# A change to a kernel

A Trainium2 kernel in Tile for eight cores. Each change is traced through the code before it is run; then its result is given, and at the end why.

## The inputs

From the reference program:

~~~python
kernel_name = 'mk_recurrent_d1_jaxref_r8_89405d'
_drawn_inputs = setup_float32
def setup_float32(seed: int=0):
    np.random.seed(seed)
    _w = jnp.asarray
    def _L0_attn_setup():
        import jax, jax.numpy as jnp
        import numpy as np
        D = 128
        H = 16
        DH = D // H
        key = jax.random.key(0)
        ks = jax.random.split(key, 7)
        s = 0.02
        return {'z': jax.random.normal(ks[0], (8, 128, D), dtype=jnp.float32), 'ln_w': jnp.ones((D,), dtype=jnp.float32), 'ln_b': jnp.zeros((D,), dtype=jnp.float32), 'W_qkv': jax.random.normal(ks[1], (D, 3 * D), dtype=jnp.float32) * s, 'b_qkv': jnp.zeros((3 * D,), dtype=jnp.float32), 'W_proj': jax.random.normal(ks[2], (D, D), dtype=jnp.float32) * s, 'b_proj': jnp.zeros((D,), dtype=jnp.float32)}
    _L0_attn_in = _L0_attn_setup()
    def _L0_ffn_setup():
        import jax, jax.numpy as jnp
        import numpy as np
        from jax import lax
        D = 128
        H = 512
        E = 8
        TOPK = 2
        key = jax.random.key(0)
        ks = jax.random.split(key, 7)
        s = 0.02
        return {'x': jax.random.normal(ks[0], (2, 256, D), dtype=jnp.float32), 'W1': jax.random.normal(ks[1], (E, D, H), dtype=jnp.float32) * s, 'b1': jnp.zeros((E, H), dtype=jnp.float32), 'W2': jax.random.normal(ks[2], (E, H, D), dtype=jnp.float32) * s, 'b2': jnp.zeros((E, D), dtype=jnp.float32), 'Wr': jax.random.normal(ks[3], (D, E), dtype=jnp.float32) * s, 'br': jnp.zeros((E,), dtype=jnp.float32)}
    _L0_ffn_in = _L0_ffn_setup()
    _d = {'L0_attn_z': _L0_attn_in['z'], 'L0_attn_ln_w': _L0_attn_in['ln_w'], 'L0_attn_ln_b': _L0_attn_in['ln_b'], 'L0_attn_W_qkv': _L0_attn_in['W_qkv'], 'L0_attn_b_qkv': _L0_attn_in['b_qkv'], 'L0_attn_W_proj': _L0_attn_in['W_proj'], 'L0_attn_b_proj': _L0_attn_in['b_proj'], 'L0_ffn_W1': _L0_ffn_in['W1'], 'L0_ffn_b1': _L0_ffn_in['b1'], 'L0_ffn_W2': _L0_ffn_in['W2'], 'L0_ffn_b2': _L0_ffn_in['b2'], 'L0_ffn_Wr': _L0_ffn_in['Wr'], 'L0_ffn_br': _L0_ffn_in['br']}
    _x0 = _d['L0_attn_z']
    _d['L0_attn_z'] = jax.random.normal(jax.random.fold_in(jax.random.key(0), 1), (4, 1024, 128), dtype=_x0.dtype)
    del _x0
    return _d
def setup_float32(seed=0):
    import zlib
    import numpy as np
    out = dict(_drawn_inputs(seed))
    spreads = {'L0_attn_ln_w': (1.0, 0.6),
     'L0_attn_ln_b': (0.0, 0.8),
     'L0_attn_b_qkv': (0.0, 0.8),
     'L0_attn_b_proj': (0.0, 0.8),
     'L0_ffn_b1': (0.0, 0.8),
     'L0_ffn_b2': (0.0, 0.1),
     'L0_ffn_br': (0.0, 0.1)}
    factors = {'L0_attn_W_qkv': 8.0, 'L0_attn_W_proj': 8.0, 'L0_ffn_W1': 2.961, 'L0_ffn_W2': 2.671}
    for name, (base, spread) in spreads.items():
        noise = np.random.default_rng([zlib.crc32(name.encode()), seed]).standard_normal(out[name].shape)
        drawn = base * np.exp(spread * noise) if base else spread * noise
        out[name] = jnp.asarray(drawn.astype(out[name].dtype))
    for name, factor in factors.items():
        out[name] = (out[name] * factor).astype(out[name].dtype)
    return out
def setup_inputs():
    return {k: jnp.asarray(v).astype(jnp.bfloat16) for k, v in setup_float32(0).items()}
~~~

## The kernel

This version passes the check below.

~~~python
import math
from contextlib import ExitStack
import concourse.bass as bass
import concourse.tile as tile
from concourse import mybir
from concourse.libnrt import (
    PhysicalAddress,
    get_dma_mask_from_physical,
    logical_to_physical_core_id,
)
FP32 = mybir.dt.float32
BF16 = mybir.dt.bfloat16
I32 = mybir.dt.int32
I16 = mybir.dt.int16
ACT = mybir.ActivationFunctionType
ALU = mybir.AluOpType
AX = mybir.AxisListType
P = 128
D = 128
H = 16
DH = 8
E = 8
HID = 512
EPS = 1e-5
LOG2E = 1.4426950408889634
QSCALE = 128.0 * LOG2E / math.sqrt(DH)
EXP_SCALE = math.log(2.0) / 128.0
EXP_STEPS = (0, 43, 85)
EXP_W = (331 / 1024, 259.5 / 1024, 206 / 1024)
EXP_BIAS = 127 * 128
DEN_LO = 1e-30
DEN_HI = 1e30
def input_shard_spec():
    return {"L0_attn_z": (("core_a", "core_b"), None, None)}
def kernel(tc, ins, outs):
    nc = tc.nc
    out = outs[0]
    z = ins["L0_attn_z"]
    ET = mybir.EngineType
    pid = nc.sync.partition_id()
    half = nc.sync.snap(pid % 2)
    off_own = half * 512
    off_oth = 512 - half * 512
    ctx = ExitStack()
    order_ctx = ExitStack()
    order_ctx.enter_context(tc.manual_schedule(engines={ET.PE, ET.Activation, ET.DVE, ET.Pool}))
    const = ctx.enter_context(tc.tile_pool(name="const", bufs=1))
    work = ctx.enter_context(tc.tile_pool(name="work", bufs=2))
    ptp = ctx.enter_context(tc.tile_pool(name="ptp", bufs=6))
    utp = ctx.enter_context(tc.tile_pool(name="utp", bufs=4))
    ywp = ctx.enter_context(tc.tile_pool(name="ywp", bufs=4))
    htp = ctx.enter_context(tc.tile_pool(name="htp", bufs=10))
    psS = ctx.enter_context(tc.tile_pool(name="psS", bufs=3, space=bass.MemoryType.PSUM))
    psA = ctx.enter_context(tc.tile_pool(name="psA", bufs=2, space=bass.MemoryType.PSUM))
    xall = const.tile([P, 8, D], BF16, name="xall")
    w1raw = const.tile([P, E, HID], BF16, name="w1raw")
    w1last = const.tile([P, E, HID], BF16, name="w1last")
    w1 = const.tile([P, E, HID], BF16, name="w1")
    w2 = const.tile([P, E, 4, D], BF16, name="w2")
    wqkv = const.tile([P, 3 * D], BF16, name="wqkv")
    wp = const.tile([P, D], BF16, name="wp")
    wr = const.tile([P, E], BF16, name="wr")
    b2 = const.tile([E, D], BF16, name="b2")
    lnw = const.tile([P, 1], BF16, name="lnw")
    lnb = const.tile([P, 1], BF16, name="lnb")
    bv = const.tile([P, 1], BF16, name="bv")
    bqk = const.tile([1, 2 * D], BF16, name="bqk")
    bpb = const.tile([P, D], BF16, name="bpb")
    brb = const.tile([P, E], BF16, name="brb")
    W1 = ins["L0_ffn_W1"]
    W2 = ins["L0_ffn_W2"]
    row = lambda ap: ap.rearrange("(o c) -> o c", o=1)
    col = lambda ap: ap.rearrange("(p o) -> p o", o=1)
    nc.sync.dma_start(out=xall[:, 0:4, :], in_=z[0, bass.ds(off_own, 512), :].rearrange("(p n) d -> p n d", n=4))
    nc.sync.dma_start(out=xall[:, 4:8, :], in_=z[0, bass.ds(off_oth, 512), :].rearrange("(p n) d -> p n d", n=4))
    def load_w1(eng, e0, e1):
        eng.dma_start(out=w1raw[:, e0:e1, :], in_=W1[e0:e1].rearrange("e d h -> d e h"))
        eng.dma_start(out=w1last[0:127, e0:e1, :],
                      in_=W1[e0:e1, 127, :].rearrange("(o e) h -> o e h", o=1).broadcast_to([127, e1 - e0, HID]))
    def load_w2(eng, e0, e1):
        eng.dma_start(out=w2[:, e0:e1], in_=W2[e0:e1].rearrange("e (p c) d -> p e c d", c=4))
    nc.scalar.preload_act_table(ACT.Sqrt)
    nc.scalar.dma_start(out=lnw[:], in_=col(ins["L0_attn_ln_w"]))
    nc.scalar.dma_start(out=lnb[:], in_=col(ins["L0_attn_ln_b"]))
    nc.scalar.dma_start(out=bqk[:], in_=row(ins["L0_attn_b_qkv"][0:2 * D]))
    load_w1(nc.sync, 0, 2)
    nc.sync.dma_start(out=w1[127:128], in_=ins["L0_ffn_b1"].rearrange("(o e) h -> o e h", o=1))
    nc.sync.dma_start(out=wqkv[:], in_=ins["L0_attn_W_qkv"][:, :])
    nc.sync.dma_start(out=wr[:], in_=ins["L0_ffn_Wr"][:, :])
    nc.sync.dma_start(out=brb[:], in_=row(ins["L0_ffn_br"]).broadcast_to([P, E]))
    load_w1(nc.sync, 2, 4)
    nc.sync.dma_start(out=b2[:], in_=ins["L0_ffn_b2"][:, :])
    load_w2(nc.sync, 0, 4)
    load_w1(nc.sync, 4, 6)
    load_w1(nc.sync, 6, 8)
    load_w2(nc.sync, 4, 8)
    nc.sync.dma_start(out=wp[:], in_=ins["L0_attn_W_proj"][:, :])
    nc.sync.dma_start(out=bv[:], in_=col(ins["L0_attn_b_qkv"][2 * D:3 * D]))
    nc.sync.dma_start(out=bpb[:], in_=row(ins["L0_attn_b_proj"]).broadcast_to([P, D]))
    def zeros(shape, name, eng=None):
        n = math.prod(shape[1:])
        t = const.tile([shape[0], n // 2], FP32, name=name)
        (eng or nc.gpsimd).memset(t[:], 0.0)
        return t[:].bitcast(BF16)
    warm = const.tile([P, 512], BF16, name="warm")
    nc.vector.memset(warm[:], 0.0)
    vaugs = [nc_v.rearrange("p (c h r) -> p c h r", c=8, h=H)
             for nc_v in [zeros([P, 8 * H * 32], "vaug0", nc.vector)]]
    ident = zeros([P, P], "ident")
    nc.gpsimd.affine_select(out=ident, in_=ident, compare_op=ALU.not_equal, fill=1.0,
                            base=0, pattern=[[-1, P]], channel_multiplier=1)
    xn = const.tile([P, 4, D], BF16, name="xn")
    nc.gpsimd.memset(xn[:, :, 127:128], 1.0)
    mhalf = const.tile([P, 4], FP32, name="mhalf")
    nc.gpsimd.memset(mhalf[:], -0.5)
    wqp = zeros([P, 512], "wqp").rearrange("p (g j r) -> p g j r", g=4, j=4)
    wkp = zeros([P, 512], "wkp").rearrange("p (g j r) -> p g j r", g=4, j=4)
    bqp = zeros([1, 512], "bqp").rearrange("p (g j r) -> p g j r", g=4, j=4)
    bkp = zeros([1, 512], "bkp").rearrange("p (g j r) -> p g j r", g=4, j=4)
    nc.gpsimd.memset(bkp[:, :, :, 8:9], 1.0)
    one = const.tile([1, 1], BF16, name="one")
    nc.gpsimd.memset(one[:], 1.0)
    onesb = const.tile([P, P], BF16, name="onesb")
    nc.gpsimd.memset(onesb[:], 1.0)
    sel = zeros([P, P], "sel")
    for j in range(4):
        nc.gpsimd.memset(sel[32 * j:32 * j + 8, 32 * j + 8:32 * j + 9], -0.5)
    qmask = const.tile([P, 2], FP32, name="qmask")
    nc.gpsimd.memset(qmask[:], 0.0)
    for j in range(4):
        nc.gpsimd.memset(qmask[32 * j:32 * j + 32, j % 2:j % 2 + 1], 1.0)
    sel18 = const.tile([P, 2, 9], BF16, name="sel18")
    idq = ident.rearrange("p (jj ci r) -> p jj ci r", jj=2, ci=2)
    nc.gpsimd.tensor_add(sel18[:], idq[:, :, 0, 0:9], idq[:, :, 1, 0:9])
    vaug = vaugs[0]
    for i in range(len(EXP_W)):
        vaugs.append(const.tile([P, 8, H, 9], BF16, name=f"vaug{i + 1}"))
    nc.gpsimd.memset(vaug[:, :, :, 8:9], 1.0)
    zp = const.tile([P, 8, D], BF16, name="zp")
    xnT = const.tile([P, 512], BF16, name="xnT")
    xT = const.tile([P, 512], BF16, name="xT")
    znT = const.tile([P, 1024], BF16, name="znT")
    lnw32 = const.tile([P, 2], FP32, name="lnw32")
    rst = const.tile([P, 2, 8], FP32, name="rst")
    mv = const.tile([P, 8, 2], FP32, name="mv")
    vv = const.tile([P, 2, 8], FP32, name="vv")
    mean = mv[:, :, 0]
    bn = const.tile([P, 8, 6], FP32, name="bn")
    sq = const.tile([P, 2, 4], FP32, name="sq")
    def stats(n0, n1):
        for n in range(n0, n1):
            nc.vector.bn_stats(out=bn[:, n, :], in_=xall[:, n, :])
    def aggr(n0, n1):
        for n in range(n0, n1):
            nc.vector.bn_aggr(out=mv[:, n, :], in_=bn[:, n, :])
        nc.vector.tensor_scalar(out=vv[:, 0, n0:n1], in0=mv[:, n0:n1, 1], scalar1=EPS, scalar2=None, op0=ALU.add)
        nc.vector.tensor_scalar(out=vv[:, 1, n0:n1], in0=mv[:, n0:n1, 1], scalar1=1.0 + EPS, scalar2=EPS * EPS,
                                op0=ALU.mult, op1=ALU.add)
    def w1_less_last(eng, e0, e1):
        eng.tensor_sub(w1[0:127, e0:e1, :], w1raw[0:127, e0:e1, :], w1last[0:127, e0:e1, :])
    def apply(n):
        nc.vector.tensor_scalar(out=zp[:, n, :], in0=xall[:, n, :], scalar1=mv[:, n, 0:1],
                                scalar2=rst[:, 1, n:n + 1], op0=ALU.subtract, op1=ALU.mult)
    def transpose4(src, n0):
        tp = psA.tile([P, 512], BF16, name="tp", tag="av")
        for n in range(4):
            nc.tensor.transpose(tp[:, n * P:(n + 1) * P], src[:, n0 + n, :], ident)
        return tp
    def warm_up(n):
        ps = psS.tile([P, 512], FP32, name="wps", tag="S")
        for _ in range(n):
            nc.tensor.matmul(ps[:], lhsT=warm[:, 0:P], rhs=warm[:], start=True, stop=True)
    warm_up(8)
    tpx = transpose4(xall, 0)
    warm_up(8)
    stats(0, 4)
    aggr(0, 4)
    nc.scalar.activation(sq[:], vv[:, :, 0:4], ACT.Sqrt)
    nc.scalar.preload_act_table(ACT.Gelu)
    stats(4, 6)
    nc.vector.reciprocal(rst[:, :, 0:4], sq[:])
    for n in range(4):
        nc.vector.tensor_scalar(
            out=xn[:, n, 0:127], in0=xall[:, n, 0:127], scalar1=mv[:, n, 0:1],
            scalar2=rst[:, 0, n:n + 1], op0=ALU.subtract, op1=ALU.mult)
    tp = psA.tile([P, 512], BF16, name="tp", tag="av")
    for n in range(4):
        nc.tensor.transpose(tp[:, n * P:(n + 1) * P], xn[:, n, :], ident)
    warm_up(3)
    w1_less_last(nc.vector, 0, 1)
    stats(6, 8)
    after = nc.vector.tensor_copy(xnT[:], tp[:])
    aggr(4, 8)
    pow_ = nc.gpsimd.tensor_tensor(out=rst[:, 1, 4:8], in0=vv[:, 1, 4:8], in1=mhalf[:], op=ALU.pow)
    bcol = const.tile([P, 8], FP32, name="bcol")
    swr = const.tile([P, E], FP32, name="swr")
    lg = const.tile([P, 4, E], FP32, name="lg")
    wts = const.tile([P, 4, E], FP32, name="wts")
    wtb = const.tile([P, 4, E], BF16, name="wtb")
    wT = const.tile([E, 512], BF16, name="wT")
    yacc = const.tile([P, 4, D], FP32, name="yacc")
    qp = const.tile([P, 4, 2, 512], BF16, name="qp")
    kp = const.tile([P, 4, 1024], BF16, name="kp")
    w1v = w1[:].rearrange("p e (h c) -> p e c h", c=4)
    def zn_half(hf):
        tp = transpose4(zp, hf * 4)
        nc.vector.tensor_scalar(out=znT[:, hf * 512:(hf + 1) * 512], in0=tp[:], scalar1=lnw32[:, 0:1],
                                scalar2=lnw32[:, 1:2], op0=ALU.mult, op1=ALU.add)
    def router():
        rps = psA.tile([P, 5, E], FP32, name="rps", tag="av")
        for n in range(4):
            nc.tensor.matmul(rps[:, n, :], lhsT=xT[:, n * P:(n + 1) * P], rhs=wr[:], start=True, stop=True)
        nc.tensor.matmul(rps[:, 4, :], lhsT=onesb[:], rhs=wr[:], start=True, stop=True)
        nc.vector.tensor_copy(swr[:], rps[:, 4, :])
        per_tok = lambda ap: ap.broadcast_to([P, 4, E])
        per_exp = lambda t: t[:].rearrange("p (o e) -> p o e", o=1).broadcast_to([P, 4, E])
        nc.vector.tensor_mul(lg[:], per_exp(swr), per_tok(mv[:, 0:4, 0:1]))
        nc.vector.tensor_sub(lg[:], rps[:, 0:4, :], lg[:])
        nc.vector.tensor_mul(lg[:], lg[:], per_tok(rst[:, 0, 0:4].rearrange("p (n o) -> p n o", o=1)))
        nc.vector.tensor_add(lg[:], lg[:], per_exp(brb))
        top8 = work.tile([P, 4, 8], FP32, name="top8", tag="top8")
        for n in range(4):
            nc.vector.max(out=top8[:, n, :], in_=lg[:, n, :])
        msk = work.tile([P, 4, E], FP32, name="msk", tag="msk")
        nc.vector.tensor_tensor(out=msk[:], in0=lg[:], in1=top8[:, :, 1:2].broadcast_to([P, 4, E]), op=ALU.is_ge)
        nc.vector.tensor_sub(lg[:], lg[:], top8[:, :, 0:1].broadcast_to([P, 4, E]))
        th = work.tile([P, 4, E], FP32, name="th", tag="th")
        nc.scalar.activation(th[:], lg[:], ACT.Tanh, scale=0.5)
        dn = work.tile([P, 4, E], FP32, name="dn", tag="dn")
        nc.vector.tensor_scalar(out=dn[:], in0=th[:], scalar1=-1.0, scalar2=1.0, op0=ALU.mult, op1=ALU.add)
        nc.vector.reciprocal(dn[:], dn[:])
        nc.vector.scalar_tensor_tensor(out=lg[:], in0=th[:], scalar=1.0, in1=dn[:], op0=ALU.add, op1=ALU.mult)
        nc.vector.tensor_mul(lg[:], lg[:], msk[:])
        rsum = work.tile([P, 4], FP32, name="rsum", tag="rsum")
        nc.vector.tensor_reduce(out=rsum[:], in_=lg[:], axis=AX.X, op=ALU.add)
        nc.vector.reciprocal(rsum[:], rsum[:])
        nc.vector.tensor_mul(wts[:], lg[:], rsum[:].rearrange("p (n o) -> p n o", o=1).broadcast_to([P, 4, E]))
        nc.vector.tensor_copy(wtb[:], wts[:])
    def b2_term():
        tp2 = psA.tile([E, 512], BF16, name="tp2", tag="av")
        for n in range(4):
            nc.tensor.transpose(tp2[:, n * P:(n + 1) * P], wtb[:, n, :], ident)
        nc.vector.tensor_copy(wT[:], tp2[:])
        yps = psA.tile([P, 4, D], FP32, name="yps", tag="av")
        for n in range(4):
            nc.tensor.matmul(yps[:, n, :], lhsT=wT[:, n * P:(n + 1) * P], rhs=b2[:], start=(n == 0), stop=True,
                             skip_group_check=True)
        nc.vector.tensor_copy(yacc[:], yps[:])
    def qk_bias():
        bcol_ps = psA.tile([P, 8], FP32, name="bcol_ps", tag="av")
        for i, (bp_) in enumerate((bqp, bkp)):
            for g in range(4):
                nc.tensor.matmul(bcol_ps[:, i * 4 + g:i * 4 + g + 1], lhsT=bp_[:, g].rearrange("p j r -> p (j r)"),
                                 rhs=one[:], start=True, stop=True)
        nc.vector.tensor_copy(bcol[:], bcol_ps[:])
    class Gelu:
        def __init__(self, e, cp, hts):
            self.e, self.cp, self.hts = e, cp, hts
            self.lag = 5 if e == 0 else 1
        def fill(self):
            self.ps = psS.tile([P, 1024], FP32, name="hp", tag="S")
            for ci in range(2):
                c = self.cp * 2 + ci
                sl = self.ps[:, ci * 512:(ci + 1) * 512]
                nc.tensor.matmul(sl, lhsT=w1v[:, self.e, c, :], rhs=xnT[:], start=True, stop=True)
        def act(self):
            ht = htp.tile([P, 1024], BF16, name="ht", tag="ht")
            nc.scalar.activation(ht[:], self.ps[:], ACT.Gelu)
            self.hts[self.cp] = ht
        def use(self):
            if self.cp == 0:
                return
            e, hts = self.e, self.hts
            yps = psA.tile([P, 4, D], FP32, name="yps", tag="av")
            for n in range(4):
                for c in range(4):
                    nc.tensor.matmul(yps[:, n, :],
                                     lhsT=hts[c // 2][:, (c % 2) * 512 + n * P:(c % 2) * 512 + (n + 1) * P],
                                     rhs=w2[:, e, c, :], start=(n == 0 and c == 0), stop=(c == 3),
                                     skip_group_check=True)
            yw = ywp.tile([P, 4, D], FP32, name="yw", tag="yw")
            nc.vector.tensor_mul(yw[:], yps[:], wts[:, :, e:e + 1].broadcast_to([P, 4, D]))
            nc.gpsimd.tensor_add(yacc[:], yacc[:], yw[:])
    class KJob:
        def __init__(self, g):
            self.g = g
        def fill(self):
            self.ps = psS.tile([P, 1024], FP32, name="kps", tag="S")
            for i in range(2):
                nc.tensor.matmul(self.ps[:, i * 512:(i + 1) * 512], lhsT=wkp[:, self.g].rearrange("p j r -> p (j r)"),
                                 rhs=znT[:, i * 512:(i + 1) * 512], start=True, stop=True)
        def act(self):
            nc.vector.tensor_scalar(out=kp[:, self.g, :], in0=self.ps[:], scalar1=bcol[:, 4 + self.g:5 + self.g],
                                    scalar2=None, op0=ALU.add)
        def use(self):
            pass
    class QJob:
        def __init__(self, g0):
            self.g0 = g0
        def fill(self):
            self.ps = psS.tile([P, 1024], FP32, name="qps", tag="S")
            for i in range(2):
                nc.tensor.matmul(self.ps[:, i * 512:(i + 1) * 512],
                                 lhsT=wqp[:, self.g0 + i].rearrange("p j r -> p (j r)"), rhs=znT[:, 0:512],
                                 start=True, stop=False, skip_group_check=True)
        def act(self):
            self.qs = []
            for i in range(2):
                g = self.g0 + i
                qs = work.tile([P, 512], BF16, name="qs", tag="qs")
                nc.scalar.activation(qs[:], self.ps[:, i * 512:(i + 1) * 512], ACT.Square, bias=bcol[:, g:g + 1])
                self.qs.append(qs)
        def post(self):
            for i in range(2):
                g = self.g0 + i
                sl = self.ps[:, i * 512:(i + 1) * 512]
                nc.tensor.matmul(sl, lhsT=sel, rhs=self.qs[i][:], start=False, stop=True, skip_group_check=True)
                qf = work.tile([P, 512], BF16, name="qf", tag="qf")
                nc.vector.tensor_scalar(out=qf[:], in0=sl, scalar1=bcol[:, g:g + 1], scalar2=QSCALE,
                                        op0=ALU.add, op1=ALU.mult)
                for hp in range(2):
                    nc.gpsimd.tensor_scalar(out=qp[:, g, hp, :], in0=qf[:], scalar1=qmask[:, hp:hp + 1], scalar2=1.0,
                                            op0=ALU.mult, op1=ALU.mult)
        def use(self):
            pass
    class VJob:
        def fill(self):
            self.ps = psS.tile([P, 1024], FP32, name="vps", tag="S")
            for c in range(8):
                nc.tensor.matmul(self.ps[:, c * P:(c + 1) * P], lhsT=znT[:, c * P:(c + 1) * P],
                                 rhs=wqkv[:, 256:384], start=(c % 4 == 0), stop=True, skip_group_check=True)
        def act(self):
            nc.vector.tensor_copy(vaug[:, :, :, 0:8], self.ps[:].rearrange("p (c h r) -> p c h r", c=8, h=H))
            for i, w in enumerate(EXP_W):
                nc.gpsimd.tensor_scalar(out=vaugs[i + 1][:], in0=vaug[:, :, :, 0:9], scalar1=w, scalar2=1.0,
                                        op0=ALU.mult, op1=ALU.mult)
        def use(self):
            pass
    class Att:
        def __init__(self, qt, rden):
            self.qt, self.rden = qt, rden
            self.av = {}
            self.left = {}
            self.ot = const.tile([P, 4, 2, 256], BF16, name="ot", tag="ot")
        def jobs(self, qb, on_dve=()):
            return [ExpJob(self, qb, g, cp, hp, (g * 8 + cp * 2 + hp) in on_dve)
                    for g in range(4) for cp in range(4) for hp in range(2)]
    class ExpJob:
        def __init__(self, att, qb, g, cp, hp, dve):
            self.att, self.qb, self.g, self.cp, self.hp, self.dve = att, qb, g, cp, hp, dve
            self.lag = 3 if dve else 0
        def fill(self):
            self.ps = psS.tile([P, 2, 2, 256], FP32, name="S", tag="S")
            for ci in range(2):
                c = self.cp * 2 + ci
                for jj in range(2):
                    r = 64 * jj
                    nc.tensor.matmul(self.ps[:, jj, ci, :], lhsT=kp[r:r + 64, self.g, c * P:(c + 1) * P],
                                     rhs=self.att.qt[r:r + 64, self.g, self.hp, self.qb * 256:(self.qb + 1) * 256],
                                     start=True, stop=True)
        def act(self):
            if self.dve:
                u = utp.tile([P, 3, 2, 2, 256], I16, name="u", tag="u")
                nc.vector.tensor_scalar(out=u[:, 0], in0=self.ps[:], scalar1=EXP_BIAS, scalar2=0.0, op0=ALU.add,
                                        op1=ALU.max)
                for i in range(1, 3):
                    nc.vector.tensor_scalar(out=u[:, i], in0=u[:, 0], scalar1=float(EXP_STEPS[i]), scalar2=None,
                                            op0=ALU.add)
                self.terms = [(vaugs[i + 1][:], u[:, i].bitcast(BF16)) for i in range(3)]
            else:
                pt = ptp.tile([P, 2, 2, 256], BF16, name="pt", tag="pt")
                nc.scalar.activation(pt[:], self.ps[:], ACT.Exp, scale=EXP_SCALE)
                self.terms = [(vaug, pt)]
        def use(self):
            att, cp, hp, g = self.att, self.cp, self.hp, self.g
            key = (self.qb, g)
            start = key not in att.av
            if start:
                att.av[key] = psA.tile([P, 2, 256], FP32, name="av", tag="av")
                att.left[key] = 8
            av = att.av[key]
            for t, (v, p) in enumerate(self.terms):
                for jj in range(2):
                    h = g * 4 + jj * 2 + hp
                    for ci in range(2):
                        r = 32 * (jj * 2 + ci)
                        nc.tensor.matmul(av[r:r + v.shape[-1], hp, :], lhsT=v[:, cp * 2 + ci, h, :], rhs=p[:, jj, ci, :],
                                         start=(start and t == 0), stop=True, skip_group_check=True)
            att.left[key] -= 1
            if att.left[key] == 0:
                if self.qb == 1 and g == 3:
                    nc.scalar.copy(att.ot[:, g, 0], av[:, 0])
                    nc.vector.tensor_copy(att.ot[:, g, 1], av[:, 1])
                else:
                    nc.vector.tensor_copy(att.ot[:, g], av[:])
    class SumJob:
        def __init__(self, att, qb):
            self.att, self.qb = att, qb
            self.started = False
        def alloc(self):
            self.ps = psS.tile([P, 2, H, 9], FP32, name="os", tag="S")
        def sums(self, gs):
            for n in range(2):
                for g in gs:
                    for hp in range(2):
                        nc.tensor.matmul(self.ps[:, n, g * 4 + hp:g * 4 + hp + 3:2, :],
                                         lhsT=self.att.ot[:, g, hp, n * P:(n + 1) * P],
                                         rhs=sel18[:].rearrange("p h r -> p (h r)"), start=not self.started, stop=True,
                                         skip_group_check=True)
                        self.started = True
        def fill(self):
            self.alloc()
            self.sums(range(4))
        def act(self):
            rd = self.att.rden
            n0 = self.qb * 2
            nc.vector.reciprocal(rd[:, n0:n0 + 2, :], self.ps[:, :, :, 8])
            self.on = work.tile([P, 2, D], BF16, name="on", tag="on")
            for n in range(2):
                nc.vector.tensor_tensor(out=self.on[:, n].rearrange("p (h r) -> p h r", h=H), in0=self.ps[:, n, :, 0:8],
                                        in1=rd[:, n0 + n].rearrange("p (h o) -> p h o", o=1).broadcast_to([P, H, 8]),
                                        op=ALU.mult)
        def use(self):
            pass
        def turn(self):
            self.tp = psA.tile([P, 256], BF16, name="tp", tag="av")
            self.onT = work.tile([P, 256], BF16, name="onT", tag="onT")
            for n in range(2):
                nc.tensor.transpose(self.tp[:, n * P:(n + 1) * P], self.on[:, n, :], ident)
        def project(self, eng):
            for n in range(2):
                sl = slice(n * P, (n + 1) * P)
                (nc.scalar.copy if eng == "act" else nc.vector.tensor_copy)(self.onT[:, sl], self.tp[:, sl])
            self.fps = psA.tile([P, 2, D], FP32, name="fps", tag="av")
            for n in range(2):
                nc.tensor.matmul(self.fps[:, n, :], lhsT=self.onT[:, n * P:(n + 1) * P], rhs=wp[:], start=(n == 0),
                                 stop=True, skip_group_check=True)
        def combine(self):
            tmp = work.tile([P, 2, D], FP32, name="tmp", tag="tmp")
            s = slice(self.qb * 2, self.qb * 2 + 2)
            nc.vector.tensor_mul(tmp[:], self.fps[:], gate[:, s])
            nc.vector.tensor_add(mine[:, s], tmp[:], base[:, s])
    def run(jobs):
        n = len(jobs)
        late = []
        for k in range(min(3, n)):
            jobs[k].fill()
        for k in range(0, n + 6, 2):
            for m in (k, k + 1):
                if m < n:
                    jobs[m].act()
                    late.append((m + getattr(jobs[m], "lag", 0), jobs[m]))
            for m in (k, k + 1):
                if m < n and hasattr(jobs[m], "post"):
                    jobs[m].post()
                if m + 3 < n:
                    jobs[m + 3].fill()
            for m, job in sorted((x for x in late if x[0] <= k), key=lambda x: getattr(x[1], "lag", 0)):
                job.use()
            late = [x for x in late if x[0] > k]
        assert not late
    class Do:
        def __init__(self, *fns, early=False):
            self.fns, self.early = fns, early
        def fill(self):
            pass
        def act(self):
            for f in self.fns if self.early else ():
                f()
        def use(self):
            for f in () if self.early else self.fns:
                f()
    crow = const.tile([P, D], FP32, name="crow")
    gate = const.tile([P, 4, D], FP32, name="gate")
    base = const.tile([P, 4, D], FP32, name="base")
    nm = const.tile([P, 4], FP32, name="nm")
    mine = const.tile([P, 4, D], BF16, name="mine")
    def make_crow():
        cps = psA.tile([P, D], FP32, name="cps", tag="av")
        nc.tensor.matmul(cps[:], lhsT=bv[:].broadcast_to([P, P]), rhs=wp[:], start=True, stop=True)
        nc.vector.tensor_add(crow[:], cps[:], bpb[:])
    def make_gate():
        nc.scalar.activation(gate[:], yacc[:], ACT.Tanh, scale=0.5)
        nc.gpsimd.tensor_scalar(out=gate[:], in0=gate[:], scalar1=0.5, scalar2=0.5, op0=ALU.mult, op1=ALU.add)
        ins = nc.gpsimd.tensor_mul(gate[:], gate[:], yacc[:])
        nc.vector.scalar_tensor_tensor(out=nm[:], in0=mv[:, 0:4, 0], scalar=-1.0, in1=rst[:, 0, 0:4], op0=ALU.mult,
                                       op1=ALU.mult)
        with tc.issue_after(ins.ins):
            for n in range(4):
                nc.gpsimd.tensor_scalar(out=base[:, n, :], in0=xall[:, n, :], scalar1=rst[:, 0, n:n + 1],
                                        scalar2=nm[:, n:n + 1], op0=ALU.mult, op1=ALU.add)
        nc.gpsimd.tensor_add(base[:], base[:], crow[:].rearrange("p (o d) -> p o d", o=1).broadcast_to([P, 4, D]))
        nc.gpsimd.tensor_mul(base[:], base[:], gate[:])
        nc.gpsimd.tensor_add(base[:], base[:], xall[:, 0:4, :])
    rden = const.tile([P, 4, H], FP32, name="rden")
    att = Att(qp, rden)
    gelus = [Gelu(e, cp, hts) for e, hts in enumerate([{} for _ in range(E)]) for cp in range(2)]
    def setup():
        with tc.issue_after(after.ins):
            setup_()
    def setup_():
        nc.vector.tensor_copy(lnw32[:, 0:1], lnw[:])
        nc.vector.tensor_copy(lnw32[:, 1:2], lnb[:])
        nc.gpsimd.tensor_copy(wqp[:, :, :, 0:8], wqkv[:, 0:128].rearrange("p (g j r) -> p g j r", g=4, j=4))
        nc.gpsimd.tensor_copy(wkp[:, :, :, 0:8], wqkv[:, 128:256].rearrange("p (g j r) -> p g j r", g=4, j=4))
        nc.gpsimd.tensor_copy(bqp[:, :, :, 0:8], bqk[:, 0:128].rearrange("p (g j r) -> p g j r", g=4, j=4))
        nc.gpsimd.tensor_copy(bkp[:, :, :, 0:8], bqk[:, 128:256].rearrange("p (g j r) -> p g j r", g=4, j=4))
    def zn0():
        with tc.issue_after(after.ins):
            zn0_()
    def zn1():
        with tc.issue_after(after.ins):
            zn1_()
    def head():
        with tc.issue_after(after.ins), tc.issue_after(pow_.ins):
            head_()
    def zn0_():
        for n in range(4):
            apply(n)
        zn_half(0)
    def zn1_():
        for n in range(4, 8):
            apply(n)
        zn_half(1)
        qk_bias()
    def head_():
        w1_less_last(nc.vector, 1, 2)
        nc.vector.tensor_copy(xT[:], tpx[:])
        router()
        w1_less_last(nc.vector, 2, 3)
        w1_less_last(nc.vector, 3, 4)
        setup()
        for e in range(4, E):
            w1_less_last(nc.gpsimd, e, e + 1)
    order = [gelus[0], Do(head, early=True), gelus[1], Do(zn0, early=True), gelus[2], Do(zn1, early=True), gelus[3], gelus[4],
             VJob(), Do(b2_term, early=True), gelus[5], KJob(0), gelus[6], gelus[7], QJob(0), gelus[8], gelus[9], KJob(1), gelus[10], KJob(2),
             gelus[11], QJob(2), gelus[12], gelus[13], KJob(3), gelus[14], gelus[15], Do(make_crow)]
    on_dve = [k for k in range(32) if k % 10 in (2, 5, 8)]
    e0 = att.jobs(0, on_dve)
    e1 = att.jobs(1, on_dve)
    s0 = SumJob(att, 0)
    s1 = SumJob(att, 1)
    exps = e0[:3] + [Do(make_gate)] + e0[3:]
    exps += e1[:8] + [s0] + e1[8:11] + [Do(s0.turn)] + e1[11:14] + [Do(lambda: s0.project("dve"))]
    exps += e1[14:15] + [Do(s0.combine)] + e1[15:30] + [Do(s1.alloc, lambda: s1.sums(range(3)))] + e1[30:]
    order_ctx.close()
    run(order)
    pe_ctx = ExitStack()
    pe_ctx.enter_context(tc.manual_schedule(engines={ET.PE}))
    run(exps)
    pe_ctx.close()
    s1.sums([3])
    s1.act()
    s1.turn()
    s1.project("act")
    ok = const.tile([P, 4 * H], FP32, name="ok")
    rsmall = rden[:].rearrange("p n h -> p (n h)")
    nbadp = const.tile([P, 1], FP32, name="nbadp")
    nc.vector.tensor_scalar(out=ok[:], in0=rsmall, scalar1=1.0 / DEN_HI, scalar2=None, op0=ALU.is_ge)
    nc.vector.scalar_tensor_tensor(out=ok[:], in0=rsmall, scalar=1.0 / DEN_LO, in1=ok[:], op0=ALU.is_le, op1=ALU.mult)
    nc.vector.tensor_reduce(out=nbadp[:], in_=ok[:], axis=AX.X, op=ALU.min)
    badb = const.tile([P, 1], BF16, name="badb")
    nc.vector.tensor_scalar(out=badb[:], in0=nbadp[:], scalar1=-1.0, scalar2=1.0, op0=ALU.mult, op1=ALU.add)
    bps = psS.tile([1, 1], FP32, name="bps", tag="S")
    nc.tensor.matmul(bps[:], lhsT=badb[:], rhs=onesb[:, 0:1], start=True, stop=True)
    s1.combine()
    badi = const.tile([1, 1], I32, name="badi")
    nc.vector.tensor_copy(badi[:], bps[:])
    nbad = nc.values_load(badi[:], engines=[ET.PE, ET.Activation, ET.DVE], min_val=0, max_val=P)
    with tc.If(nbad != 0):
        smax = const.tile([P, 4, 4, P], BF16, name="smax")
        qm = const.tile([P, 4, 2, 512], BF16, name="qm")
        rden2 = const.tile([P, 4, H], FP32, name="rden2")
        nc.vector.memset(smax[:], 0.0)
        nc.vector.memset(qm[:], 0.0)
        for n in range(4):
            for g in range(4):
                for j in range(4):
                    r = 32 * j
                    sp = psS.tile([P, 1024], FP32, name="sp", tag="S")
                    for i in range(2):
                        nc.tensor.matmul(sp[:, i * 512:(i + 1) * 512], lhsT=qp[r:r + 8, g, j % 2, n * P:(n + 1) * P],
                                         rhs=kp[r:r + 8, g, i * 512:(i + 1) * 512], start=True, stop=True)
                    mx = work.tile([P, 1], FP32, name="mx", tag="mx")
                    nc.vector.tensor_reduce(out=mx[:], in_=sp[:], axis=AX.X, op=ALU.max)
                    nc.vector.tensor_scalar(out=smax[:, n, g, r + 8:r + 9], in0=mx[:], scalar1=-1.0, scalar2=None,
                                            op0=ALU.mult)
        for g in range(4):
            tp = psA.tile([P, 512], BF16, name="tp", tag="av")
            for n in range(4):
                nc.tensor.transpose(tp[:, n * P:(n + 1) * P], smax[:, n, g, :], ident)
            for j in range(4):
                nc.vector.tensor_copy(qm[32 * j:32 * j + 32, g, j % 2], tp[32 * j:32 * j + 32])
                nc.vector.tensor_copy(qm[32 * j:32 * j + 8, g, j % 2], qp[32 * j:32 * j + 8, g, j % 2])
        att2 = Att(qm, rden2)
        for qb in range(2):
            run(att2.jobs(qb))
            s2 = SumJob(att2, qb)
            s2.fill()
            s2.act()
            s2.turn()
            s2.project("dve")
            s2.combine()
    every = [const.tile([P, 7, 2, D], BF16, name=f"every{i}") for i in range(2)]
    with tc.collective(replica_groups=[list(range(8))], shared_outs=[e[:] for e in every], sems=2) as cc:
        for arm in tc.SwitchCoreId([ET.Pool], n=256):
            r = arm.logical % 8
            phys = logical_to_physical_core_id(arm.logical - r, arm.node_id_4, trn_type="TRN2")
            pa = PhysicalAddress.from_phys(phys)
            if r == 0:
                cc.wait_entry_barrier(synchronizes=[e[:] for e in every])
                for i in range(2):
                    cc.wait_inc(cc.sems[i], 7 * 8, acquire=[every[i][:]])
            else:
                mask = get_dma_mask_from_physical(arm.pa.phys, phys)
                m8 = 0
                for b in range(16):
                    if mask >> b & 1 and bin(m8).count("1") < 8:
                        m8 |= 1 << b
                for i in range(2):
                    cc.remote_dma(every[i][:, r - 1], mine[:, 2 * i:2 * i + 2], remote_sem=cc.sems[i], pid=pa.pnc,
                                  routing_id=pa.rid, dma_engine_mask=m8)
    ov = out.rearrange("b s d -> (b s) d").rearrange("(r p n) d -> p r n d", r=8, p=P, n=4)
    with tc.If(nc.sync.snap(pid) == 0):
        nc.sync.dma_start(out=ov[:, 0], in_=mine[:])
        for i in range(2):
            nc.sync.dma_start(out=ov[:, 1:8, 2 * i:2 * i + 2], in_=every[i][:])
    ctx.close()
~~~

## The check

Each version is built for the chip and then run in the instruction-level simulator with its race detector on. The run must end, and the outputs must be finite and agree with the reference within bounds. A version can fail by a data race, a semaphore race, a deadlock, NaN or inf, wrong values, a read of memory that it has not written, or a refusal by the build. The simulator fills memory that was never written with NaN and refuses most reads of bytes that still belong to an earlier tile. Tile gives a tile its slot at its first write; tiles of one tag take their slots in the order in which the code first writes them, while other ready work may be reordered; a deadlock over slots is found when the kernel is built. The race detector takes semaphore waits and drains, with what follows from them, as order. Queue order serves between TensorE's matmuls and transposes, except in the row-tile case below; on another engine it does not order a compute instruction's write after an earlier compute instruction's read, whatever the distance. It also counts as data races, when nothing orders them, two engines on one PSUM bank and 32-partition quadrant, reads included; two matmuls from different row tiles of one tiling mode into one bank and quadrant; and two Pool instructions in which different Q7 cores both read or both write the same 16 partitions, the cores being counted from each operand's start partition. A wait on an engine's compute instruction covers its earlier compute instructions. Most reads of SBUF or PSUM bytes last written under another tensor's name are refused, padding included.

## Change 1, to the kernel above

~~~diff
--- before.py
+++ after.py
@@ -80,14 +80,14 @@
     def load_w2(eng, e0, e1):
         eng.dma_start(out=w2[:, e0:e1], in_=W2[e0:e1].rearrange("e (p c) d -> p e c d", c=4))
     nc.scalar.preload_act_table(ACT.Sqrt)
+    nc.scalar.dma_start(out=wr[:], in_=ins["L0_ffn_Wr"][:, :])
+    nc.scalar.dma_start(out=brb[:], in_=row(ins["L0_ffn_br"]).broadcast_to([P, E]))
     nc.scalar.dma_start(out=lnw[:], in_=col(ins["L0_attn_ln_w"]))
     nc.scalar.dma_start(out=lnb[:], in_=col(ins["L0_attn_ln_b"]))
     nc.scalar.dma_start(out=bqk[:], in_=row(ins["L0_attn_b_qkv"][0:2 * D]))
     load_w1(nc.sync, 0, 2)
     nc.sync.dma_start(out=w1[127:128], in_=ins["L0_ffn_b1"].rearrange("(o e) h -> o e h", o=1))
     nc.sync.dma_start(out=wqkv[:], in_=ins["L0_attn_W_qkv"][:, :])
-    nc.sync.dma_start(out=wr[:], in_=ins["L0_ffn_Wr"][:, :])
-    nc.sync.dma_start(out=brb[:], in_=row(ins["L0_ffn_br"]).broadcast_to([P, E]))
     load_w1(nc.sync, 2, 4)
     nc.sync.dma_start(out=b2[:], in_=ins["L0_ffn_b2"][:, :])
     load_w2(nc.sync, 0, 4)
@@ -186,12 +186,6 @@
     tp = psA.tile([P, 512], BF16, name="tp", tag="av")
     for n in range(4):
         nc.tensor.transpose(tp[:, n * P:(n + 1) * P], xn[:, n, :], ident)
-    warm_up(3)
-    w1_less_last(nc.vector, 0, 1)
-    stats(6, 8)
-    after = nc.vector.tensor_copy(xnT[:], tp[:])
-    aggr(4, 8)
-    pow_ = nc.gpsimd.tensor_tensor(out=rst[:, 1, 4:8], in0=vv[:, 1, 4:8], in1=mhalf[:], op=ALU.pow)
     bcol = const.tile([P, 8], FP32, name="bcol")
     swr = const.tile([P, E], FP32, name="swr")
     lg = const.tile([P, 4, E], FP32, name="lg")
@@ -207,36 +201,48 @@
         nc.vector.tensor_scalar(out=znT[:, hf * 512:(hf + 1) * 512], in0=tp[:], scalar1=lnw32[:, 0:1],
                                 scalar2=lnw32[:, 1:2], op0=ALU.mult, op1=ALU.add)
     def router():
-        rps = psA.tile([P, 5, E], FP32, name="rps", tag="av")
-        for n in range(4):
-            nc.tensor.matmul(rps[:, n, :], lhsT=xT[:, n * P:(n + 1) * P], rhs=wr[:], start=True, stop=True)
-        nc.tensor.matmul(rps[:, 4, :], lhsT=onesb[:], rhs=wr[:], start=True, stop=True)
         nc.vector.tensor_copy(swr[:], rps[:, 4, :])
+        yield
         per_tok = lambda ap: ap.broadcast_to([P, 4, E])
         per_exp = lambda t: t[:].rearrange("p (o e) -> p o e", o=1).broadcast_to([P, 4, E])
         nc.vector.tensor_mul(lg[:], per_exp(swr), per_tok(mv[:, 0:4, 0:1]))
+        yield
         nc.vector.tensor_sub(lg[:], rps[:, 0:4, :], lg[:])
+        yield
         nc.vector.tensor_mul(lg[:], lg[:], per_tok(rst[:, 0, 0:4].rearrange("p (n o) -> p n o", o=1)))
+        yield
         nc.vector.tensor_add(lg[:], lg[:], per_exp(brb))
+        yield
         top8 = work.tile([P, 4, 8], FP32, name="top8", tag="top8")
         for n in range(4):
             nc.vector.max(out=top8[:, n, :], in_=lg[:, n, :])
         msk = work.tile([P, 4, E], FP32, name="msk", tag="msk")
+        ex = work.tile([P, 4, E], FP32, name="ex", tag="ex")
+        yield
+        nc.vector.tensor_sub(ex[:], lg[:], top8[:, :, 0:1].broadcast_to([P, 4, E]))
         nc.vector.tensor_tensor(out=msk[:], in0=lg[:], in1=top8[:, :, 1:2].broadcast_to([P, 4, E]), op=ALU.is_ge)
-        nc.vector.tensor_sub(lg[:], lg[:], top8[:, :, 0:1].broadcast_to([P, 4, E]))
         th = work.tile([P, 4, E], FP32, name="th", tag="th")
-        nc.scalar.activation(th[:], lg[:], ACT.Tanh, scale=0.5)
+        nc.scalar.activation(th[:], ex[:], ACT.Tanh, scale=0.5)
+        yield
+        yield
+        yield
         dn = work.tile([P, 4, E], FP32, name="dn", tag="dn")
         nc.vector.tensor_scalar(out=dn[:], in0=th[:], scalar1=-1.0, scalar2=1.0, op0=ALU.mult, op1=ALU.add)
+        yield
         nc.vector.reciprocal(dn[:], dn[:])
-        nc.vector.scalar_tensor_tensor(out=lg[:], in0=th[:], scalar=1.0, in1=dn[:], op0=ALU.add, op1=ALU.mult)
-        nc.vector.tensor_mul(lg[:], lg[:], msk[:])
+        yield
+        nc.vector.scalar_tensor_tensor(out=ex[:], in0=th[:], scalar=1.0, in1=dn[:], op0=ALU.add, op1=ALU.mult)
+        yield
+        nc.vector.tensor_mul(ex[:], ex[:], msk[:])
+        yield
         rsum = work.tile([P, 4], FP32, name="rsum", tag="rsum")
-        nc.vector.tensor_reduce(out=rsum[:], in_=lg[:], axis=AX.X, op=ALU.add)
+        nc.vector.tensor_reduce(out=rsum[:], in_=ex[:], axis=AX.X, op=ALU.add)
+        yield
         nc.vector.reciprocal(rsum[:], rsum[:])
-        nc.vector.tensor_mul(wts[:], lg[:], rsum[:].rearrange("p (n o) -> p n o", o=1).broadcast_to([P, 4, E]))
+        yield
+        nc.vector.tensor_mul(wts[:], ex[:], rsum[:].rearrange("p (n o) -> p n o", o=1).broadcast_to([P, 4, E]))
+    def b2_term():
         nc.vector.tensor_copy(wtb[:], wts[:])
-    def b2_term():
         tp2 = psA.tile([E, 512], BF16, name="tp2", tag="av")
         for n in range(4):
             nc.tensor.transpose(tp2[:, n * P:(n + 1) * P], wtb[:, n, :], ident)
@@ -245,7 +251,9 @@
         for n in range(4):
             nc.tensor.matmul(yps[:, n, :], lhsT=wT[:, n * P:(n + 1) * P], rhs=b2[:], start=(n == 0), stop=True,
                              skip_group_check=True)
-        nc.vector.tensor_copy(yacc[:], yps[:])
+        yw = ywp.tile([P, 4, D], FP32, name="yw", tag="yw")
+        nc.vector.tensor_copy(yw[:], yps[:])
+        nc.gpsimd.tensor_add(yacc[:], yacc[:], yw[:])
     def qk_bias():
         bcol_ps = psA.tile([P, 8], FP32, name="bcol_ps", tag="av")
         for i, (bp_) in enumerate((bqp, bkp)):
@@ -256,7 +264,7 @@
     class Gelu:
         def __init__(self, e, cp, hts):
             self.e, self.cp, self.hts = e, cp, hts
-            self.lag = 5 if e == 0 else 1
+            self.lag = 1
         def fill(self):
             self.ps = psS.tile([P, 1024], FP32, name="hp", tag="S")
             for ci in range(2):
@@ -278,9 +286,12 @@
                                      lhsT=hts[c // 2][:, (c % 2) * 512 + n * P:(c % 2) * 512 + (n + 1) * P],
                                      rhs=w2[:, e, c, :], start=(n == 0 and c == 0), stop=(c == 3),
                                      skip_group_check=True)
-            yw = ywp.tile([P, 4, D], FP32, name="yw", tag="yw")
+            yw = ywp.tile([P, 4, D], FP32, name="yw", tag="yw") if e else yacc
             nc.vector.tensor_mul(yw[:], yps[:], wts[:, :, e:e + 1].broadcast_to([P, 4, D]))
-            nc.gpsimd.tensor_add(yacc[:], yacc[:], yw[:])
+            if e:
+                nc.gpsimd.tensor_add(yacc[:], yacc[:], yw[:])
+            if e == 1:
+                b2_term()
     class KJob:
         def __init__(self, g):
             self.g = g
@@ -440,10 +451,10 @@
             s = slice(self.qb * 2, self.qb * 2 + 2)
             nc.vector.tensor_mul(tmp[:], self.fps[:], gate[:, s])
             nc.vector.tensor_add(mine[:, s], tmp[:], base[:, s])
-    def run(jobs):
+    def run(jobs, filled=0):
         n = len(jobs)
         late = []
-        for k in range(min(3, n)):
+        for k in range(filled, min(3, n)):
             jobs[k].fill()
         for k in range(0, n + 6, 2):
             for m in (k, k + 1):
@@ -496,45 +507,44 @@
     att = Att(qp, rden)
     gelus = [Gelu(e, cp, hts) for e, hts in enumerate([{} for _ in range(E)]) for cp in range(2)]
     def setup():
-        with tc.issue_after(after.ins):
-            setup_()
-    def setup_():
-        nc.vector.tensor_copy(lnw32[:, 0:1], lnw[:])
-        nc.vector.tensor_copy(lnw32[:, 1:2], lnb[:])
         nc.gpsimd.tensor_copy(wqp[:, :, :, 0:8], wqkv[:, 0:128].rearrange("p (g j r) -> p g j r", g=4, j=4))
         nc.gpsimd.tensor_copy(wkp[:, :, :, 0:8], wqkv[:, 128:256].rearrange("p (g j r) -> p g j r", g=4, j=4))
         nc.gpsimd.tensor_copy(bqp[:, :, :, 0:8], bqk[:, 0:128].rearrange("p (g j r) -> p g j r", g=4, j=4))
         nc.gpsimd.tensor_copy(bkp[:, :, :, 0:8], bqk[:, 128:256].rearrange("p (g j r) -> p g j r", g=4, j=4))
-    def zn0():
-        with tc.issue_after(after.ins):
-            zn0_()
-    def zn1():
-        with tc.issue_after(after.ins):
-            zn1_()
-    def head():
-        with tc.issue_after(after.ins), tc.issue_after(pow_.ins):
-            head_()
-    def zn0_():
-        for n in range(4):
-            apply(n)
-        zn_half(0)
-    def zn1_():
-        for n in range(4, 8):
-            apply(n)
-        zn_half(1)
-        qk_bias()
-    def head_():
-        w1_less_last(nc.vector, 1, 2)
-        nc.vector.tensor_copy(xT[:], tpx[:])
-        router()
-        w1_less_last(nc.vector, 2, 3)
-        w1_less_last(nc.vector, 3, 4)
-        setup()
         for e in range(4, E):
             w1_less_last(nc.gpsimd, e, e + 1)
-    order = [gelus[0], Do(head, early=True), gelus[1], Do(zn0, early=True), gelus[2], Do(zn1, early=True), gelus[3], gelus[4],
-             VJob(), Do(b2_term, early=True), gelus[5], KJob(0), gelus[6], gelus[7], QJob(0), gelus[8], gelus[9], KJob(1), gelus[10], KJob(2),
-             gelus[11], QJob(2), gelus[12], gelus[13], KJob(3), gelus[14], gelus[15], Do(make_crow)]
+    nc.scalar.copy(xT[:], tpx[:])
+    rps = psA.tile([P, 5, E], FP32, name="rps", tag="av")
+    for n in range(4):
+        nc.tensor.matmul(rps[:, n, :], lhsT=xT[:, n * P:(n + 1) * P], rhs=wr[:], start=True, stop=True)
+    nc.tensor.matmul(rps[:, 4, :], lhsT=onesb[:], rhs=wr[:], start=True, stop=True)
+    w1_less_last(nc.vector, 0, 1)
+    stats(6, 8)
+    after = nc.vector.tensor_copy(xnT[:], tp[:])
+    aggr(4, 8)
+    w1_less_last(nc.vector, 1, 2)
+    pow_ = nc.gpsimd.tensor_tensor(out=rst[:, 1, 4:8], in0=vv[:, 1, 4:8], in1=mhalf[:], op=ALU.pow)
+    setup()
+    fill_ins = [lambda: w1_less_last(nc.vector, 2, 3)]
+    fill_ins += [lambda n=n: apply(n) for n in range(4)]
+    fill_ins += [lambda: nc.vector.tensor_copy(lnw32[:, 0:1], lnw[:]), lambda: nc.vector.tensor_copy(lnw32[:, 1:2], lnb[:])]
+    fill_ins += [lambda n=n: apply(n) for n in range(4, 7)]
+    fill_ins += [lambda: zn_half(0), lambda: apply(7), qk_bias, lambda: w1_less_last(nc.vector, 3, 4), lambda: zn_half(1)]
+    order_ctx.close()
+    gelus[0].fill()
+    gelus[1].fill()
+    gelus[2].fill()
+    order_ctx.enter_context(tc.manual_schedule(engines={ET.DVE}))
+    for _ in router():
+        if fill_ins:
+            fill_ins.pop(0)()
+    for f in fill_ins:
+        f()
+    order_ctx.close()
+    order = [gelus[0], gelus[1], gelus[2], gelus[3], gelus[4],
+             VJob(), gelus[5], KJob(0),
+             gelus[6], gelus[7], QJob(0), gelus[8], gelus[9], KJob(1), gelus[10], KJob(2), gelus[11], QJob(2),
+             gelus[12], gelus[13], KJob(3), gelus[14], gelus[15], Do(make_crow)]
     on_dve = [k for k in range(32) if k % 10 in (2, 5, 8)]
     e0 = att.jobs(0, on_dve)
     e1 = att.jobs(1, on_dve)
@@ -543,8 +553,7 @@
     exps = e0[:3] + [Do(make_gate)] + e0[3:]
     exps += e1[:8] + [s0] + e1[8:11] + [Do(s0.turn)] + e1[11:14] + [Do(lambda: s0.project("dve"))]
     exps += e1[14:15] + [Do(s0.combine)] + e1[15:30] + [Do(s1.alloc, lambda: s1.sums(range(3)))] + e1[30:]
-    order_ctx.close()
-    run(order)
+    run(order, filled=3)
     pe_ctx = ExitStack()
     pe_ctx.enter_context(tc.manual_schedule(engines={ET.PE}))
     run(exps)
~~~

### Trace

1. Hunks in order.
 - DMA: the loads of `wr` and `brb` move from `nc.sync` to the front of `nc.scalar`.
 - Head: `warm_up(3)` goes. The block from `w1_less_last(nc.vector, 0, 1)` to `pow_` moves below the class definitions.
 - `router()` becomes a generator. Its `rps` matmuls move out, and a new tile `ex` (work pool, tag "ex") replaces the in-place `lg`.
 - `b2_term` takes the `wtb` copy and adds to `yacc` through a `yw` tile on Pool.
 - `Gelu`: lag is 1 everywhere, e=0 writes `yacc` directly, and e=1 calls `b2_term`.
 - `run` gains `filled`.
 - Set-up: all `issue_after(after/pow_)` wrappers go. ACT copies `tpx` to `xT`. `fill_ins` is interleaved with the router under a DVE-only manual schedule. `order` loses its early `Do` entries.

2. DMA moves. `wr` and `brb` keep their tiles and sources, and each has one writer. The readers, the `rps` matmuls (`rhs=wr[:]`) and `tensor_add(lg[:], lg[:], per_exp(brb))`, come later in the trace, so Tile derives waits from the tile accesses. A plain load is allowed on the ACT queue.

3. Names. Is `rps` bound when the router reads it? `rps = psA.tile([P, 5, E]...)` runs in the kernel body before `for _ in router()`, so the closure finds it. At `after = nc.vector.tensor_copy(xnT[:], tp[:])`, is `tp` still the `xn` transpose? The `tp` inside `zn_half` is local, and the kernel-level rebinding is in the later `If`. `head`, `zn0`, `zn1` and `setup_` have no references left. `after` and `pow_` are merely unused.

4. psA slots (2, tag "av"), by first write: `tpx` s0, `tp` s1, then `rps`, which needs a free slot. `tpx` is freed by `nc.scalar.copy(xT[:], tpx[:])`, which precedes the `rps` matmuls, and those read `xT` anyway. Can this region lock up?
 - ACT order is Sqrt, Gelu preload, copy. Sqrt waits for DVE's `aggr(0, 4)`, which depends only on the loads.
 - PE order is `tpx`, warm, `tp` transposes, `rps`. The `xn` transposes need the DVE `xn` writes, which need `reciprocal` after Sqrt.
 - DVE's `xnT` copy needs `tp`, which stands ahead of `rps` on PE.
 The chain is acyclic.

5. ACT as a PSUM reader. `tpx` is bf16 in PSUM, and the Trainium skill's PSUM page lets ScalarE read any dtype there at element alignment. The output is SBUF bf16. Copy is among the cheap functions that the skill's ScalarE page puts in every table set. `tpx` has one bank to itself, while PE's following writes go to `tp` in the other bank. `rps` reuses s0 only after Tile's release wait on the copy.

6. Generator count.
 - Yields: after `swr`, mul, sub, mul, add (5), after top8 (6), three after Tanh (9), `dn`, reciprocal, combine, mask, reduce, reciprocal (15).
 - `fill_ins`: 1 + 4 + 2 + 3 + 5 = 15.
 - Trip 1 issues `w1_less_last(2,3)`; trips 2–5 apply 0–3; 6–7 the `lnw32` columns; 8–10 apply 4–6; 11 `zn_half(0)`; 12 apply 7; 13 `qk_bias`; 14 `w1_less_last(3,4)`; 15 `zn_half(1)`.
 After the last trip the generator resumes and writes `wts`. Nothing is skipped.

7. Writers before readers in those trips.
 - `apply(0..3)` reads `rst[:, 1, 0:4]`, written by `reciprocal(rst[:, :, 0:4], sq[:])`.
 - `apply(4..7)` reads `rst[:, 1, 4:8]` from `pow_`, traced earlier; `vv` comes from `aggr(4, 8)`, traced before that.
 - `zn_half(0)` on trip 11 reads `zp` 0–3 and both `lnw32` columns, all written by trip 7. `zn_half(1)` on trip 15 reads `zp` 4–7, done by trip 12.
 - `qk_bias` reads `bqp` and `bkp`, filled by `setup()`.

8. psA slots in this region. `rps` is last read at `tensor_sub(lg[:], rps[:, 0:4, :], lg[:])`, before trip 3. The `zn_half(0)` tile, `bcol_ps` and the `zn_half(1)` tile follow, each read on DVE before the next one that must reuse its slot. Could the fixed DVE order block? DVE at trip 11 waits on PE transposes whose inputs were issued on DVE by trip 5 and whose slot was freed by the `xnT` copy or that subtract. A `yps` from a Gelu cannot take a slot earlier, because first writes of a tag follow code order.

9. Router values. `ex = lg - max`, `msk` compares the unmodified `lg` with the second maximum, and Tanh reads `ex`. The rest is the old arithmetic with `ex` in place of `lg`. Tanh is on ACT and depends only on `ex`; the first ten Gelu acts need only their fills. DVE's wait at `dn` therefore resolves.

10. Prefill. Gelus 0, 1 and 2 take the three psS slots, the warm tiles being released after their matmuls. They need `w1` for e=0 and e=1 and `xnT`, all traced earlier; row 127 comes from the `b1` DMA. `run(order, filled=3)` starts with `range(3, 3)`, which is empty. At k=0 acts 0 and 1 free two slots for fills 3 and 4. At k=2 acts 2 and 3 allow fills 5 (VJob, with `znT` complete) and 6. Does a QJob hold a slot too long? Q0 is index 10: at k=10 it posts before fill 13. Q2 is index 17: at k=16, fill 19 takes job 16's slot, then 17 posts, then fill 20. No fill needs a slot whose release comes later.

11. `yacc`. With lag 1, gelus[1] (index 1) is used at k=2 and writes `yacc` through `yw = ... if e else yacc`. gelus[3] is used at k=4: Pool adds `yw`, then `b2_term` runs, its Pool add coming after. Both the first write and the adds are tracked on one tile. `yw` has 4 buffers. `wtb` is written inside `b2_term` before its transposes. Last trips: gelus[15] is index 22, used at k=24, and `make_crow` at 23 is used there too; the loop reaches k=28, so `late` empties.

12. Pool. `setup()` now comes right after `pow_`; its `w1` subtractions wait only on loads, and no load waits on Pool. The new `yacc` add starts at partition 0, as its neighbours do, so each core stays on its own 16 partitions. Pool never touches PSUM: `b2_term` evacuates with `nc.vector.tensor_copy(yw[:], yps[:])`.

13. The removed `issue_after` wrappers gave queue order only; data order for `zp`, `znT`, `xT` and `w1` follows from tile accesses. Space: `ex` adds two 128-byte slots, and growth is small.

14. Weighing. No fault was found. The riskiest new access is `rps` sharing the two psA slots with `tpx`, `tp` and the `zn_half` tiles under a fixed DVE order; it is closed by the ACT copy of `tpx` and the early subtract that frees `rps`. Residual risk lies in reopening a manual schedule for DVE alone beside automatically ordered engines. The forecast is a pass.

Verdict before the run: it passes the check (chance of passing: 86 in 100).

### Result

The version passed the check.

## Why change 1 passed

A near version read memory that it had not written, or went out of bounds:

~~~text
concourse.bass_interp.WorkerFailure: Worker process crashed during simulation: 1 (exit code 1), 2 (exit code 1), 3 (exit code 1), 4 (exit code 1), 5 (exit code 1), 6 (exit code 1), 7 (exit code 1), 8 (exit code 1)
Worker 1 raised RuntimeError: Attempt to read data for sbuf tensor yacc_268 (id: 54) accessed memory that's uninitialized
(The other workers' errors are in this exception's `raised`, and on stderr.)
~~~

From that version to this one:

~~~diff
--- before.py
+++ after.py
@@ -265,5 +265,5 @@
         def __init__(self, e, cp, hts):
             self.e, self.cp, self.hts = e, cp, hts
-            self.lag = 5 if e == 0 else 1
+            self.lag = 1
         def fill(self):
             self.ps = psS.tile([P, 1024], FP32, name="hp", tag="S")
~~~

The riskiest point is the first write of `yacc`. In this change `b2_term` no longer fills it with a copy. It adds through Pool, and only e=0 writes it without reading it first: `yw = ywp.tile(...) if e else yacc`, then `nc.vector.tensor_mul(yw[:], ...)`. Every other expert, and `b2_term`, runs `tensor_add(yacc[:], yacc[:], yw[:])`, which reads it.

`self.lag = 1` keeps the order right. `gelus[1]` (e=0) is at index 1, due at 1 + 1 = 2, so it is used at k=2. `gelus[3]` (e=1) is at index 3, due at 4, so it is used at k=4. The writer is traced first, and Tile then orders the Pool add behind it.

The near version kept `5 if e == 0`: `gelus[1]` became due at 6 and was used at k=6, after the e=1 add and the `b2_term` add at k=4. That fits its message, which names `yacc` as uninitialized; the reading instruction, likely the e=1 `tensor_add`, is not named. The rule is the checker's: a `tensor_add` that reads a tile before any write to it is refused. In the kernel before the change the lag of 5 was needed. There `b2_term`, an early `Do` at index 9, wrote `yacc` by `tensor_copy` among the acts of k=8, and the lag held the e=0 add (`gelus[1]` at index 2, due at 7) back to the uses of k=8, behind that copy; with lag 1 it would have run at k=4, before it.

On a chip. No chip run of this version is shown, and a pass in the simulator leaves that open.

The trace in hindsight. Step 11 decided it: it sets the e=0 write at k=2 and the e=1 add at k=4, which recounts correctly, as do `gelus[15]` at index 22 and its use at k=24. The 15 yields against 15 `fill_ins` also recount. The result settles the doubt in step 14 over psA slots under a DVE-only manual schedule, and step 8's question about blocking, for the build and the simulator only. Step 11 gives the right order but does not say that the old lag of 5 would have reversed it.

To carry over. When a change turns an accumulator's initial copy into an add and makes another job its first writer, compute from index plus lag the trip at which each job runs, and check that the writer's comes before every add's.
